# A change to a kernel

A Trainium2 kernel in raw Bass. Each change is traced through the code before it is run; then its result is given, and at the end why.

## The inputs

From the reference program:

~~~python
kernel_name = 'mk_cond_resid_d4_seqx_r4_aca9e0'
~~~

The reference program's inputs, by name, type and shape:

~~~text
x: float32 [64, 64, 512]
itok_B_1_198: int32 [64]
itok_B_0_7: int32 [64]
fside_8xS_0: float32 [8, 64]
L0_cond_weights: float32 [200, 64, 64]
L1_cond_weights: float32 [8, 64, 64]
L2_cond_weights: float32 [8, 64, 64]
L3_cond_Wg: float32 [512, 2048]
L3_cond_Wu: float32 [512, 2048]
L3_cond_Wd: float32 [2048, 512]
L3_cond_Ag: float32 [8, 512, 16]
L3_cond_Bg: float32 [8, 16, 2048]
L3_cond_Au: float32 [8, 512, 16]
L3_cond_Bu: float32 [8, 16, 2048]
L3_cond_Ad: float32 [8, 2048, 16]
L3_cond_Bd: float32 [8, 16, 512]
~~~

## The kernel

This version passes the check below. Parts that the changes do not touch are left out, as marked.

~~~python
from contextlib import ExitStack
import concourse.bass as bass
from concourse import mybir
F32 = mybir.dt.float32
F32R = mybir.dt.float32r
I32 = mybir.dt.int32
U32 = mybir.dt.uint32
ALU = mybir.AluOpType
ACT = mybir.ActivationFunctionType
P = 128
SAMPLES, C, T = 64, 64, 512
ADAPTERS, RANK = 8, 16
HIDDEN = 2048
KC = T // P
BLOCKS = HIDDEN // P
PAIRS = SAMPLES // 2
HALVES = 2
HPAIRS = PAIRS // HALVES
TP = 4
TILES = HPAIRS // TP
TOK = TP * P
STEPS = BLOCKS * TILES
BODY = 2 * TILES
TURNS = STEPS // BODY
CHUNKS = ((0, 512), (512, 1024), (1024, 1536), (1536, 1664))
WCOLS = CHUNKS[-1][1]
GATE, UP, DOWN, ADOWN = (lo for lo, _ in CHUNKS)
NCH = len(CHUNKS)
ACH = 2
ADAPTERS_IN = -1
FIRST_BLOCK = ((), (), (0, 1), (2, 3))
CONV = ACH + NCH * BLOCKS
DB = TP + 1
BCH = 4
BCOLS = BLOCKS * 2 * P // BCH
def cond_resid_kernel(nc, x, subject, adapter, w0_rows, w1_rows, w2_rows, bias_t, w_all, a_all, b_rows, bd_rows, out):
    b_table = nc.dram_tensor("b_table", (2 * P * BLOCKS, 2 * P), F32).ap()
    e_table = nc.dram_tensor("e_table", (ADAPTERS * C, C), F32).ap()
    x3_next = nc.dram_tensor("x3_next", (HPAIRS, P, T), F32).ap()
    with ExitStack() as ctx:
# ... lines 41 to 46 left out
        xt_hi = sb("xt_hi", [P, KC, TILES * TOK], F32R)
        xt_lo = sb("xt_lo", [P, KC, TILES * TOK], F32R)
# ... lines 49 to 52 left out
        w_hi = sb("w_hi", [P, 2, WCOLS], F32R)
        w_lo = sb("w_lo", [P, 2, WCOLS], F32R)
# ... lines 55 to 66 left out
        eb_hi = sb("eb_hi", [P, TP, C], F32R)
        eb_lo = sb("eb_lo", [P, TP, C], F32R)
        eb_raw = sb("eb_raw", [P, TP, C])
        e_sum = sb("e_sum", [P, TP, C])
        ea_one = sb("ea_one", [P, 1, P])
        eb_one = sb("eb_one", [P, 1, C])
# ... lines 73 to 99 left out
        pd = [bank(f"pd{i}") for i in range(2)]
        pv = bank("pv")
        px = bank("px")
        layer_bank = [pd[0], pd[1], px, pv]
# ... lines 104 to 106 left out
        eb_four = [eb_raw[:, :, :], four(acc[:, 15, 0:TP * C]), four(acc[:, 15, TP * C:2 * TP * C]),
                   four(h_hi[:, 1, 0:TP * C].bitcast(F32)), eb_raw[:, :, :]]
# ... lines 109 to 111 left out
        b_parts = [[u[:, part, j * BCOLS:(j + 1) * BCOLS] for part in range(2)] for j in range(2)] \
            + [[xt[:, j, TOK:TOK + BCOLS] for xt in (xt_hi, xt_lo)] for j in range(2)]
# ... lines 114 to 116 left out
        b_in = [sem(f"b_in{i}") for i in range(BCH)]
        bdn_in = sem("bdn_in")
        raw_in = [sem(f"raw_in{c}") for c in range(NCH)]
        b_out = [sem(f"b_out{i}") for i in range(BCH)]
# ... lines 121 to 142 left out
        e_add = sem("e_add")
# ... lines 144 to 153 left out
        xt_done = sem("xt_done")
        a_mm = sem("a_mm")
        ua_hi = sem("ua_hi")
        ua_done = sem("ua_done")
        sel_done = sem("sel_done")
        sel_mm = sem("sel_mm")
        u_done = sem("u_done")
        v_zero = sem("v_zero")
# ... lines 162 to 169 left out
        down_mm = sem("down_mm")
        down_add = sem("down_add")
# ... lines 172 to 179 left out
        def conv(half, blk, c):
            if isinstance(blk, int) and blk == ADAPTERS_IN:
                return CONV * half + NCH + c + 1
            if isinstance(blk, int) and blk == 0:
                return CONV * half + c + 1
            return blk * NCH + (CONV * half + ACH + c + 1)
        def raw_loads(half, blk, c):
            if c >= ACH:
                return blk + (BLOCKS * half + 1)
            if isinstance(blk, int) and blk <= 0:
                return (BLOCKS + 1) * half + (2 if blk == ADAPTERS_IN else 1)
            return blk + ((BLOCKS + 1) * half + 2)
# ... lines 192 to 194 left out
        def adds(n): return n + 1
        def comb(q):
            return q + (TILES + 1 - HPAIRS)
        def layer_in(j, first_half):
            if first_half:
                tail = slice((TILES - 1) * TOK, TILES * TOK)
                return xt_hi[:, j, tail], xt_lo[:, j, tail]
            return xn_hi[:, :], xn_lo[:, :]
        def lows(q):
            if isinstance(q, int) and q < HPAIRS:
                return q // 2 + 1
            return q + (HPAIRS // 2 - HPAIRS + 1)
        ua_parts = [(xn_hi[:, :], xn_lo[:, :]), (ya_hi[:, :], ya_lo[:, :])]
# ... lines 208 to 217 stand in the diff
            def load_raw(half, blk, c):
                lo, hi = CHUNKS[c]
                if not isinstance(blk, int):
                    src = w_all[bass.ds(blk, 1), :, lo:hi].rearrange("a p n -> (a p) n")
                elif blk == ADAPTERS_IN:
                    src = a_all[:, lo:hi]
                else:
                    src = w_all[blk, :, lo:hi]
# ... lines 226 to 231 left out
            def store_b(j):
                sp.wait_ge(b_lo_done, j + 1)
                table = b_table.rearrange("(g p k) n -> g p (k n)", g=2, k=BLOCKS)
                for part in range(2):
                    sp.dma_start(table[part, :, j * BCOLS:(j + 1) * BCOLS],
                                 b_parts[j][part].bitcast(F32)).then_inc(b_out[j], 16)
            def load_xn(q, slot):
                src = (x[2 * q:2 * q + 2] if isinstance(q, int) else x[bass.ds(q * 2, 2)])
# ... lines 240 to 244 left out
            for s in range(2):
                sp.dma_start(bias_src[s * C:(s + 1) * C, :], bias_t).then_inc(ints_in, 16)
# ... lines 247 to 252 left out
            sp.wait_ge(e_add, 1)
            sp.dma_start(e_table.rearrange("(j p) n -> p j n", p=P), e_sum[:, :, :]).then_inc(e_out, 16)
            load_b(2)
            load_b(3)
            for c in range(ACH):
                sp.wait_ge(w_done, conv(0, 0, c))
                load_raw(0, ADAPTERS_IN, c)
# ... lines 260 to 263 left out
            for j in range(1, BCH):
# ... lines 265 to 274 left out
            def store_y(half, t):
                first = 2 * TP * (half * TILES + t)
                sp.wait_ge(y_add, half * HPAIRS + TP * (t + 1))
                sp.dma_start(out[first:first + 2 * TP].rearrange("(q s) c t -> (s c) q t", s=2),
# ... lines 279 to 283 left out
            def after_conversion(half, i, k, last):
                blk = i * 2 + k // TILES
                if isinstance(i, int) and i == 0 and k < TILES:
                    chunks = FIRST_BLOCK[k]
                else:
                    chunks = (k % TILES,)
                for c in chunks:
                    if not last:
                        sp.wait_ge(w_done, conv(half, blk + 1, c))
                        load_raw(half, blk + 2, c)
                    elif half + 1 < HALVES:
                        if k < TILES:
                            sp.wait_ge(w_done, conv(half, blk + 1, c))
                            load_raw(half + 1, 0, c)
                        else:
                            sp.wait_ge(w_done, conv(half + 1, 0, c))
                            load_raw(half + 1, ADAPTERS_IN if c < ACH else 1, c)
            def body(half, i, last):
                for k in range(BODY):
                    blk = i * 2 + (k // TILES)
# ... lines 304 to 314 left out
                    if half == 0 and k % TILES == TILES - 1:
                        slot = k // TILES
                        q = blk + HPAIRS
                        sp.wait_ge(layer_add, q + 1)
                        if isinstance(blk, int):
                            dst = x3_next[blk]
                        else:
                            dst = x3_next[bass.ds(blk, 1)].rearrange("a p t -> (a p) t")
# ... lines 323 to 326 left out
            for half in range(HALVES):
                for c in range(ACH):
                    sp.wait_ge(w_done, conv(half, ADAPTERS_IN, c))
# ... lines 330 to 342 left out
            for j in range(BCH):
                sp.wait_ge(b_out[j], 2 * 16)
            sp.wait_ge(e_out, 16)
        @block.gpsimd
        def _(gp):
            chain = [0]
            def link(ins):
                chain[0] += 1
                ins.then_inc(pool_step, 1)
                gp.wait_ge(pool_step, chain[0])
            gp.iota(p_int[:, 0:1], [[0, 1]], base=0, channel_multiplier=1).then_inc(consts, 1)
            gp.iota(r_int[:, :], [[1, RANK]], base=P, channel_multiplier=-1).then_inc(consts, 1)
            link(gp.memset(ident[:, :], 0.0))
            gp.affine_select(out=ident[:, :], in_=ident[:, :], compare_op=ALU.not_equal, fill=1.0, base=0,
                             pattern=[[-1, P]], channel_multiplier=1).then_inc(consts, 1)
            def wait_before_gather(semaphore, value):
                gp.wait_ge(semaphore, value)
                gp.sem_inc(may_gather, 1)
            def gather_rows(dst, table, rows, semaphore):
                gp.indirect_dma_start(out=dst, out_offset=None, in_=table,
                                      in_offset=bass.IndirectOffsetOnAxis(ap=rows.bitcast(U32), axis=0)
                                      ).then_inc(semaphore, 16)
            def gather_tile(e):
                gp.wait_ge(idx_done, 1)
                gp.wait_ge(e_sum_done, 1)
                for j in range(TP):
                    q = (e - 1) * TP + j
                    gather_rows(ea_four[e][:, j, :], w0_rows, idx_w[:, q, 0:1], e_tile_in[e - 1])
                gp.wait_ge(e_out, 16)
                for j in range(TP):
                    q = (e - 1) * TP + j
                    gather_rows(eb_four[e][:, j, :], e_table, idx_w[:, q, 1:2], e_tile_in[e - 1])
            def gather_b(half, m, parity, slot):
                for j in range(TP):
                    q = half * HPAIRS + (m % TILES) * TP + j
                    gp.indirect_dma_start(
# ... lines 379 to 381 left out
            def comb_in(e):
                gp.wait_ge(e_hi_done, e + 1)
                gp.tensor_tensor(et_lo[:, 0:1, :], em_one[:, :, :], et_hi[:, 0:1, :], ALU.subtract)
                gp.tensor_tensor(eb_lo[:, 0:1, :], eb_one[:, :, :], eb_hi[:, 0:1, :], ALU.subtract
                                 ).then_inc(e_lo_done, 1)
                gp.wait_ge(e_masked, e - 1)
                gp.tensor_tensor(e_sum[:, 0:1, :], ea_one[:, :, 0:C], eb_one[:, :, :], ALU.add
                                 ).then_inc(e_sum_done, 1)
            def comb_out(e):
                gp.wait_ge(bd_hi_done, e)
                gp.tensor_tensor(bd_lo[:, 0:1, :], em_one[:, :, :], bd_hi[:, 0:1, :], ALU.subtract
                                 ).then_inc(bd_done, 1)
            def split_x(q, j, source, first_half):
                hi, lo = layer_in(j, first_half)
                gp.wait_ge(lx_hi, q + 1)
                gp.tensor_tensor(lo, source, hi, ALU.subtract).then_inc(lx_lo_p, 1)
            def next_block(parity, count):
                gp.tensor_scalar(idx_b[:, parity, :], idx_b[:, 1 - parity, :], 1.0, None, ALU.add
                                 ).then_inc(idx_next, 1)
                wait_before_gather(idx_next, count)
            def split_odd(t):
                for j in (1, 3):
                    split_x(t * TP + j, j, acc[:, t * TP + j, :], True)
            def step_lo(slot, n):
                gp.wait_ge(h_hi_done, n + 1)
                gp.tensor_tensor(h_lo[:, slot, :], h[:, :], h_hi[:, slot, :], ALU.subtract
                                 ).then_inc(h_lo_done, 1)
            def half_start(half):
                gp.tensor_copy(idx_b[:, 0, :], idx_b0[:, :]).then_inc(idx_next, 1)
                gp.wait_ge(idx_next, BLOCKS * half + 1)
                if half:
                    gp.wait_ge(up_mm, half * STEPS)
                else:
                    gp.wait_ge(b_out[0], 2 * 16)
                for m in range(2):
                    gather_b(half, m, 0, m)
# ... lines 418 to 423 stand in the diff
                        gp.wait_ge(b_out[j], 2 * 16)
            def early_steps(half):
                for t in range(EARLY):
                    if half == 0 and t + 2 < TILES:
                        split_odd(t + 2)
                    step_lo(t % 2, half * STEPS + t)
                    gp.wait_ge(up_mm, half * STEPS + t + 1)
                    m = t + 2
                    if m == TILES:
# ... lines 433 to 436 left out
            def clear_v(t):
                gp.wait_ge(v_done, t + 1)
                gp.memset(vacc[:, t * TOK:(t + 1) * TOK], 0.0).then_inc(v_zero, 1)
            def pair_work(i, k):
# ... lines 441 to 443 left out
                if c == 0:
                    src = (idx_w[:, q, :] if isinstance(q, int)
                           else idx_w[:, bass.ds(q, 1), :].rearrange("p a b -> p (a b)"))
                    gp.tensor_copy(idx_now[:, :], src).then_inc(pool_step, 1)
                    if not (isinstance(q, int) and q == HPAIRS):
                        gp.wait_ge(e_sum_done, e)
# ... lines 450 to 452 left out
                elif c == 1:
                    comb_in(e)
                elif c == 2:
                    split_x(q, 0, xn[:, slot, :], False)
                    comb_out(e)
            def body(half, i, last, start=0):
                for k in range(start, BODY):
                    n = i * BODY + (half * STEPS + k)
# ... lines 461 to 464 left out
                        if m % TILES == 0:
                            next_block((m // TILES) % 2, i * 2 + (BLOCKS * half + m // TILES + 1))
                        wait_before_gather(up_mm, n + 2)
                        gather_b(half, m, (m // TILES) % 2, m % 2)
                    if half == 0:
# ... lines 470 to 478 stand in the diff
                body(half, 0, False, start=EARLY - 1)
                with gp.Fori(1, TURNS - 1) as i:
                    body(half, i, False)
                body(half, TURNS - 1, True)
        @block.scalar
        def _(act):
            def copy(dst, src):
                return act.activation(dst, src, ACT.Copy)
            def comb_in(e, n):
                act.wait_ge(e_t_done, e + 1)
                if not (isinstance(e, int) and e == 0):
# ... lines 490 to 492 left out
            def comb_out(e, n, layers):
                act.wait_ge(e_masked, e)
                if not (isinstance(layers, int) and layers == 0):
# ... lines 496 to 498 left out
            def split_x(q, j, source, first_half):
                hi, _ = layer_in(j, first_half)
                copy(hi, source).then_inc(lx_hi, 1)
            def w_high(half, blk, c, slot):
                lo, hi = CHUNKS[c]
                act.wait_ge(raw_in[c], raw_loads(half, blk, c) * 16)
                copy(w_hi[:, slot, lo:hi], w_raw[:, lo:hi]).then_inc(w_hi_done, 1)
            def transpose(half, t):
                g = half * TILES + t
                if g == 1:
                    for j in range(2, BCH):
                        act.wait_ge(b_out[j], 2 * 16)
                for c, psum in enumerate(tile_banks(t)[0]):
                    act.wait_ge(tr_mm, g * KC + c + 1)
                    copy(xt_hi[:, c, t * TOK:(t + 1) * TOK], psum[:, :]).then_inc(xt_hi_done, 1)
            def products(half, t):
                g = half * TILES + t
                for m, psum in enumerate(tile_banks(t)[1]):
                    act.wait_ge(a_mm, g * 2 + m + 1)
# ... lines 518 to 521 left out
                    copy(ua_parts[m][0], psum[:, :]).then_inc(ua_hi, 1)
            def opening(events):
                for what, m in events:
                    if what == "comb_in":
                        comb_in(m, TP)
                    elif what == "comb_out" and m:
                        comb_out(m, TP, (m - 1) * TP)
# ... lines 529 to 537 left out
                    elif what == "w":
                        for c in range(ACH if m == ADAPTERS_IN else NCH):
                            w_high(0, m, c, 1 if m == ADAPTERS_IN else 0)
                    elif what == "transpose":
                        transpose(0, m)
                    elif what == "products":
                        products(0, m)
            def step_silu(n, slot):
                act.wait_ge(gate_mm, n + 1)
                act.wait_ge(h_done, hs(n))
                act.activation(silu[:, :], pg[slot][:, :], ACT.Silu).then_inc(silu_done, 1)
            def step_hi(n, slot, first=False):
                act.wait_ge(h_done, hs(n + 1))
                if not first:
                    act.wait_ge(down_mm, downs((n - 1) * DB))
                copy(h_hi[:, slot, :], h[:, :]).then_inc(h_hi_done, 1)
            def v_high(half, t):
                cols = slice(t * TOK, (t + 1) * TOK)
                act.wait_ge(v_masked, half * TILES + t + 1)
                act.wait_ge(up_mm, (half + 1) * STEPS - TILES + t + 1)
                copy(u[:, 0, cols], vacc[:, cols]).then_inc(v_hi_done, 1)
            def pair_work(i, k):
# ... lines 560 to 562 left out
                if c == 1:
                    comb_in(e, 1)
                elif c == 2:
                    if isinstance(q, int) and q == HPAIRS:
# ... lines 567 to 570 left out
                    comb_out(e, 1, q)
            def first_block(half, k):
                for c in FIRST_BLOCK[k]:
                    act.wait_ge(a_mm, 2 * TILES * (half + 1))
                    if half and c >= ACH:
                        act.wait_ge(down_mm, downs(half * STEPS * DB))
# ... lines 577 to 585 stand in the diff
                        comb_in(t + 3, TP)
                    products(half, t + 1)
                    if half == 0 and t + 3 <= TILES:
                        comb_out(t + 3, TP, (t + 2) * TP)
                    first_block(half, t)
                    if half == 0 and t < 2:
                        pair_work(0, t)
            def body(half, i, last, start=0):
                first = isinstance(i, int) and i == 0
                for k in range(start, BODY):
                    n = i * BODY + (half * STEPS + k)
                    c, slot = k % TILES, k // TILES
                    blk = i * 2 + slot
                    if last and k > TILES:
                        v_high(half, k - TILES - 1)
                    if not (last and k == BODY - 1):
                        step_silu(n + 1, (k + 1) % 2)
                        step_hi(n + 1, (k + 1) % 2)
                    if first and slot == 0:
                        if k >= EARLY:
                            first_block(half, k)
                    elif not (last and (slot == 1 and half + 1 == HALVES)):
                        act.wait_ge(down_mm, downs((n - c) * DB))
                        if last and slot == 1:
                            w_high(half + 1, 0, c, 0)
                        else:
                            w_high(half, blk + 1, c, 1 - slot)
                    if half == 0:
                        pair_work(i, k)
            opening(OPENING)
# ... lines 616 to 619 left out
            for half in range(HALVES):
                if half:
                    for c in range(ACH):
                        act.wait_ge(up_mm, half * STEPS)
                        w_high(half, ADAPTERS_IN, c, 1)
                    transpose(half, 0)
                    v_high(half - 1, TILES - 1)
                    products(half, 0)
# ... lines 628 to 634 left out
        def _(dve):
            chain = [0]
            def link(ins):
                chain[0] += 1
                ins.then_inc(dve_step, 1)
                dve.wait_ge(dve_step, chain[0])
            def masked(dst, src, n):
                return dve.tensor_tensor(
                    dst[:, 0:n, :].rearrange("p j (s d) -> p j s d", s=2),
                    src.unsqueeze(2).to_broadcast([P, n, 2, C]),
                    half_mask[:, :].unsqueeze(1).unsqueeze(3).to_broadcast([P, n, 2, C]), ALU.mult)
            def comb_in(e):
# ... lines 647 to 654 left out
                masked(em_four, ea_four[e][:, :, C:2 * C], TP).then_inc(e_t_done, 1)
# ... lines 656 to 661 left out
                dve.tensor_tensor(e_sum[:, :, :], ea_four[e][:, :, 0:C], eb_four[e], ALU.add
# ... lines 663 to 665 left out
                dve.tensor_tensor(eb_lo[:, :, :], eb_four[e], eb_hi[:, :, :], ALU.subtract
                                  ).then_inc(e_lo_done, 1)
            def comb_in_one(e):
                dve.wait_ge(e_in, (e - TILES) * 2 * 16)
                dve.wait_ge(bd_done, e - 1)
                masked(em_one, ea_one[:, :, C:2 * C], 1).then_inc(e_t_done, 1)
# ... lines 672 to 678 stand in the diff
                    masked(em_four if n == TP else em_one, e_sum[:, 0:n, :], n).then_inc(e_masked, 1)
                if isinstance(e, int) and 0 < e <= TILES:
                    dve.wait_ge(bd_hi_done, e)
                    dve.tensor_tensor(bd_lo[:, :, :], em_four, bd_hi[:, :, :], ALU.subtract
                                      ).then_inc(bd_done, 1)
            def w_low(half, blk, c, slot):
                lo, hi = CHUNKS[c]
                dve.wait_ge(w_hi_done, conv(half, blk, c))
                dve.tensor_tensor(w_lo[:, slot, lo:hi], w_raw[:, lo:hi], w_hi[:, slot, lo:hi],
                                  ALU.subtract).then_inc(w_done, 1)
            def add_layer(q, dst, psum, bias_col):
                dve.wait_ge(layer_mm, q + 1)
                dve.scalar_tensor_tensor(out=dst, in0=psum[:, :], scalar=bias_col, in1=dst,
                                         op0=ALU.add, op1=ALU.add).then_inc(layer_add, 1)
            def transpose(half, t):
                g = half * TILES + t
                cols = slice(t * TOK, (t + 1) * TOK)
                for c, psum in enumerate(tile_banks(t)[0]):
                    dve.wait_ge(xt_hi_done, g * KC + c + 1)
                    dve.tensor_tensor(xt_lo[:, c, cols], psum[:, :], xt_hi[:, c, cols], ALU.subtract
                                      ).then_inc(xt_done, 1)
            def products(half, t):
                g = half * TILES + t
                for m, psum in enumerate(tile_banks(t)[1]):
# ... lines 703 to 709 stand in the diff
                    first = 2 * (half * HPAIRS + t * TP + j)
                    if g * TP + j >= 2:
                        dve.wait_ge(sel_mm, g * TP + j - 1)
                    dve.tensor_tensor(
                        sel[:, j % 2],
                        pattern[:, :, :].unsqueeze(2).to_broadcast([P, 2, 2, 4 * RANK]),
                        onehot[:, first:first + 2].unsqueeze(1).unsqueeze(3).to_broadcast([P, 2, 2, 4 * RANK]),
# ... lines 717 to 723 stand in the diff
                if half:
                    dve.wait_ge(bdown_mm, (half - 1) * HPAIRS + TP * (t + 1))
                dve.wait_ge(sel_mm, (g + 1) * TP)
                for m, psum in enumerate(tile_banks(t)[2]):
                    dve.tensor_tensor(
                        u[:, m, t * TOK:(t + 1) * TOK].rearrange("p (j s c) -> p j s c", j=TP, s=2),
                        psum[:, :].rearrange("p (j s c) -> p j s c", j=TP, s=2),
                        half_mask[:, :].unsqueeze(1).unsqueeze(3).to_broadcast([P, TP, 2, C]),
                        ALU.mult).then_inc(u_done, 1)
            def opening(events):
                for what, m in events:
                    if what == "comb_in":
                        comb_in(m)
                    elif what == "comb_out":
                        comb_out(m, TP)
                    elif what == "b":
# ... lines 740 to 742 left out
                        if m == BCH - 1:
                            dve.wait_ge(b_lo_done, BCH)
                            dve.memset(vacc[:, :], 0.0).then_inc(v_zero, 1)
# ... lines 746 to 751 left out
                    elif what == "layer":
# ... lines 753 to 755 left out
                                dve.wait_ge(lx_lo_p, lows(q))
                            add_layer(q, acc[:, q, :], layer_bank[j], bias[:, q:q + 1])
                    elif what == "w":
                        for c in range(ACH if m == ADAPTERS_IN else NCH):
                            w_low(0, m, c, 1 if m == ADAPTERS_IN else 0)
# ... lines 761 to 768 stand in the diff
            link(dve.tensor_scalar(p_int[:, 5:6], p0, 6, None, ALU.logical_shift_right))
            link(dve.tensor_copy(half_mask[:, 1:2], p_int[:, 5:6]))
            link(dve.tensor_scalar(half_mask[:, 0:1], half_mask[:, 1:2], -1.0, 1.0, ALU.mult, ALU.add))
            def numbers():
                dve.tensor_scalar(p_int[:, 1:2], p0, 4, None, ALU.logical_shift_right)
# ... lines 774 to 783 left out
                for s in range(2):
                    rows = slice(s * C, (s + 1) * C)
# ... lines 786 to 789 left out
                dve.tensor_scalar(idx_w[:, :, 0], pair_su[:, :], float(C), p_f[:, 1:2], ALU.mult, ALU.add)
                dve.tensor_scalar(idx_w[:, :, 1], pair_ad[:, :], float(C), p_f[:, 1:2], ALU.mult, ALU.add)
# ... lines 792 to 805 left out
            def step_h(n, slot, first=False):
                dve.wait_ge(up_mm, n + 1)
                dve.wait_ge(silu_done, silus(n + 1))
                if not first:
                    dve.wait_ge(h_lo_done, n)
                dve.tensor_tensor(h[:, :], silu[:, :], pu[slot][:, :], ALU.mult).then_inc(h_done, 1)
            def v_low(half, t):
                cols = slice(t * TOK, (t + 1) * TOK)
                dve.wait_ge(v_hi_done, half * TILES + t + 1)
                dve.tensor_tensor(u[:, 1, cols], vacc[:, cols], u[:, 0, cols], ALU.subtract).then_inc(v_done, 1)
            def v_mask(half, t):
                cols = slice(t * TOK, (t + 1) * TOK)
                first = 2 * (half * HPAIRS + t * TP)
                dve.wait_ge(down_add, adds(((half + 1) * STEPS - TILES + t + 1) * DB))
                v3 = vacc[:, cols].rearrange("p (s c) -> p s c", c=C)
                dve.tensor_tensor(
                    v3, v3, onehot[:, first:first + 2 * TP].unsqueeze(2).to_broadcast([P, 2 * TP, C]),
                    ALU.mult).then_inc(v_masked, 1)
            def finish(half, t):
                for j in range(TP):
# ... lines 826 to 833 stand in the diff
                    else:
                        j = b if b < 2 else b - 1
                        dst, psum = acc[:, t * TP + j, :], pd[j % 2]
                    dve.tensor_tensor(dst, psum[:, :], dst, ALU.add).then_inc(down_add, 1)
            def pair_work(i, k):
# ... lines 839 to 843 left out
                elif c == 2:
                    comb_out(e, 1)
                elif c == 3:
                    dve.wait_ge(lx_lo_p, lows(q))
                    add_layer(q, xn[:, slot, :], px,
                              bias[:, q:q + 1] if isinstance(q, int) else bias[:, bass.ds(q, 1)])
            def early_steps(half):
                for t in range(EARLY):
                    if half == 0:
# ... lines 853 to 869 stand in the diff
                        pair_work(0, t)
            def body(half, i, last, start=0):
                first = isinstance(i, int) and i == 0
                for k in range(start, BODY):
                    n = i * BODY + (half * STEPS + k)
                    c, slot = k % TILES, k // TILES
                    blk = i * 2 + slot
                    if last and k > TILES:
                        v_low(half, k - TILES - 1)
                    if not (last and k == BODY - 1):
                        step_h(n + 1, (k + 1) % 2)
                    if k >= start + (1 if start else 0):
                        add_down(n, c)
                    if last and slot == 1:
                        v_mask(half, c)
                    if first and slot == 0:
# ... lines 886 to 888 left out
                    elif not last or slot == 0:
                        w_low(half, blk + 1, c, 1 - slot)
# ... lines 891 to 896 left out
            opening(OPENING[:2])
            tables()
            opening(OPENING[2:])
            dve.wait_ge(bdn_hi_done, 1)
            dve.tensor_tensor(bdn_lo[:, :], silu[:, :], bdn_hi[:, :], ALU.subtract).then_inc(bdn_done, 1)
            dve.sem_inc(h_done, 1)
            dve.sem_inc(down_add, 1)
            for half in range(HALVES):
                if half:
                    for c in range(ACH):
# ... lines 907 to 914 stand in the diff
                with dve.Fori(1, TURNS - 1) as i:
                    body(half, i, False)
                body(half, TURNS - 1, True)
            v_low(HALVES - 1, TILES - 1)
            finish(HALVES - 1, TILES - 1)
        @block.tensor
        def _(pe):
            def split_product(psum, w_parts, x_parts, chunks=1, close=True, fresh=True):
                done = 0
                for c in range(chunks):
                    for wi, xi in ((0, 0), (0, 1), (1, 0)):
                        ins = pe.matmul(psum, w_parts[wi](c), x_parts[xi](c), start=(fresh and done == 0),
                                        stop=(close and done == 3 * chunks - 1))
                        done += 1
                return ins
# ... lines 930 to 936 stand in the diff
            def layer(q, j, psum, first_half):
                hi, lo = layer_in(j, first_half)
                pe.wait_ge(lx_lo_v if first_half and q % 2 == 0 else lx_lo_p, lows(q))
                split_product(psum[:, :], [lambda c: bd_hi[:, j, :], lambda c: bd_lo[:, j, :]],
                              [lambda c: hi, lambda c: lo]).then_inc(layer_mm, 1)
            def layers(t):
                pe.wait_ge(bd_done, t + 1)
                for j in range(TP):
                    layer(t * TP + j, j, layer_bank[j], True)
            def transpose(half, t):
# ... lines 947 to 951 left out
                for c, psum in enumerate(tile_banks(t)[0]):
                    for j in range(TP):
                        ins = pe.transpose(psum[:, j * P:(j + 1) * P],
                                           acc[:, t * TP + j, c * P:(c + 1) * P], ident[:, :])
                    ins.then_inc(tr_mm, 1)
# ... lines 957 to 974 stand in the diff
                            ins = pe.matmul(psum[:, j * P:(j + 1) * P],
                                            sel[:, j % 2, part].rearrange("p s e -> p (s e)"),
                                            ua_parts[m][part][:, j * P:(j + 1) * P],
                                            start=(part == 0), stop=(part == 1))
                    ins.then_inc(sel_mm, 1)
            def hidden(half, m, n, t, wslot, slot, blk, loads, selections=0):
                psum, base, done = ((pg[slot], GATE, gate_mm), (pu[slot], UP, up_mm))[m]
                cols = slice(t * TOK, (t + 1) * TOK)
                pe.wait_ge(w_done, conv(half, blk, m))
                if not (isinstance(n, int) and n % STEPS == 0):
                    pe.wait_ge(*((silu_done, silus(n - 1)), (h_done, hs(n - 1)))[m])
                split_product(psum[:, :],
                              [lambda c, w=w: w[:, wslot, base + c * P:base + (c + 1) * P] for w in (w_hi, w_lo)],
                              [lambda c, s=s: s[:, c, cols] for s in (xt_hi, xt_lo)],
                              chunks=KC, close=False)
                if m == 0:
                    pe.wait_ge(b_got_in[slot], loads)
                if selections:
                    pe.wait_ge(u_done, selections)
                for j in range(TP):
                    ins = pe.matmul(psum[:, j * P:(j + 1) * P], b_got[:, slot, j, m * P:(m + 1) * P],
# ... lines 996 to 1002 stand in the diff
                    if b == 0:
# ... lines 1004 to 1009 stand in the diff
                                            [lambda c, s=s: s[:, slot, :] for s in (h_hi, h_lo)])
                    else:
                        j = b if b < 2 else b - 1
                        ins = split_product(pd[j % 2][:, :],
# ... lines 1014 to 1019 stand in the diff
                    q = t * TP + j
                    if j >= 2:
                        pe.wait_ge(y_add, half * HPAIRS + q - 1)
                    split_product(pd[q % 2][:, :],
                                  [lambda c, m=m: u[:, m, q * P:(q + 1) * P] for m in range(2)],
                                  [lambda c, w=w: w[:, :] for w in (bdn_hi, bdn_lo)]
                                  ).then_inc(bdown_mm, 1)
            def opening(events):
                for what, m in events:
                    if what == "comb_out":
                        if m:
                            pe.wait_ge(e_add, m)
# ... lines 1032 to 1034 left out
                    elif what == "layer":
# ... lines 1036 to 1038 left out
                    elif what == "products":
                        products(0, m)
                    elif what == "select":
                        select(0, m)
            def early_steps(half):
                g0, n0 = half * TILES, half * STEPS
# ... lines 1045 to 1072 stand in the diff
                if c == 2:
                    pe.wait_ge(layer_add, q)
                    combine(comb(q), 1)
                elif c == 3:
                    pe.wait_ge(e_add, comb(q) + 1)
                    pe.wait_ge(bd_done, comb(q))
                    layer(q, 0, px, False)
            def body(half, i, last, start=0):
                for k in range(start, BODY):
                    n = i * BODY + (half * STEPS + k)
                    slot = k // TILES
                    m = k + 1
                    nxt = (half, n + 1, m % TILES, (m // TILES) % 2, m % 2, i * 2 + m // TILES,
                           i * (BODY * TP * 8) + ((half * STEPS + m) // 2 + 1) * TP * 16,
                           (half * TILES + TILES) * 2 if start and k == start else 0)
                    if not (last and k == BODY - 1):
                        hidden(nxt[0], 0, *nxt[1:])
                        hidden(nxt[0], 1, *nxt[1:])
                    if last and k > TILES + 1:
                        pe.wait_ge(y_add, half * HPAIRS + TP * (k - TILES - 1))
                    if not (start and k == start):
                        down(half, n, slot, k % 2, i * 2 + slot)
                    if last and k > TILES:
                        pe.wait_ge(down_add, adds((n + 1) * DB))
# ... lines 1097 to 1101 left out
            opening(OPENING)
            for half in range(HALVES):
                if half:
                    pe.wait_ge(silu_done, silus(half * STEPS))
                    pe.wait_ge(h_done, hs(half * STEPS))
                    transpose(half, 0)
                    products(half, 0)
                    pe.wait_ge(y_add, half * HPAIRS - TP)
                    finish(half - 1, TILES - 1)
                    select(half, 0)
# ... lines 1112 to 1120 left out
def kernel(x, itok_B_1_198, itok_B_0_7, fside_8xS_0, L0_cond_weights, L1_cond_weights, L2_cond_weights,
# ... lines 1122 to 1128 left out
    def by_block(w):
        return a(w).reshape(KC, P, BLOCKS, P).transpose(2, 1, 0, 3).reshape(BLOCKS, P, KC * P)
    def adapters_in(w):
        return a(w).reshape(ADAPTERS, KC, P, RANK).transpose(2, 1, 0, 3).reshape(P, KC * P)
    def adapters_out(w):
        return a(w).reshape(P, BLOCKS, 1, P)
    def with_transposed(w):
        return np.concatenate([a(w), a(w).transpose(0, 2, 1)], axis=2).reshape(-1, 2 * C)
    arrays = {
# ... lines 1138 to 1142 left out
        "w2_rows": a(L2_cond_weights).reshape(-1, C),
# ... lines 1144 to 1156 left out
    out = nc.dram_tensor("out", (SAMPLES, C, T), F32, kind="ExternalOutput").ap()
# ... lines 1158 to 1160 left out
    return r.results[0]["out"]
~~~

## The check

Each version is built for the chip and then run in the instruction-level simulator with its race detector on. The run must end, and the outputs must be finite and agree with the reference within bounds. A version can fail by a data race, a semaphore race, a deadlock, NaN or inf, wrong values, a read of memory that it has not written, or a refusal by the build. The simulator fills memory that was never written with NaN and refuses most reads of bytes that still belong to an earlier tile.

## Change 1, to the kernel above

~~~diff
--- before.py
+++ after.py
@@ -208,10 +208,12 @@
         def tile_banks(t):
             if t == 0:
                 return pg + pu, pg, pu
-            return [pd[0], pd[1], px, pv], pd, [px, pv]
-        OPENING = (("comb_in", 0), ("comb_out", 0), ("b", 0), ("b", 1), ("w", 0), ("x", 0), ("b", 2), ("b", 3),
-                   ("w", ADAPTERS_IN), ("comb_in", 1), ("comb_out", 1), ("layer", 0), ("x", 1),
-                   ("transpose", 0), ("products", 0), ("comb_in", 2), ("comb_out", 2), ("select", 0))
+            return [px, pv, pd[0], pd[1]], [px, pv], [px, pv]
+        def combination_bank(e):
+            return pd[0] if isinstance(e, int) and 2 < e <= TILES else px
+        OPENING = (("comb_in", 0), ("comb_out", 0), ("b", 0), ("b", 1), ("w", 0), ("x", 0), ("comb_in", 1),
+                   ("w", ADAPTERS_IN), ("comb_out", 1), ("b", 2), ("layer", 0), ("transpose", 0), ("x", 1),
+                   ("b", 3), ("products", 0), ("comb_in", 2), ("comb_out", 2), ("select", 0))
         EARLY = TILES - 1
         @block.sync
         def _(sp):
@@ -418,6 +420,7 @@
                 if half:
                     clear_v(TILES - 1)
                 else:
+                    split_odd(1)
                     gather_tile(3)
                     gather_tile(4)
                     for j in range(1, BCH):
@@ -470,9 +473,9 @@
                         pair_work(i, k)
                         if last and k > TILES:
                             clear_v(k - TILES - 1)
-            for t in range(2):
-                gather_tile(t + 1)
-                split_odd(t)
+            gather_tile(1)
+            split_odd(0)
+            gather_tile(2)
             for half in range(HALVES):
                 half_start(half)
                 early_steps(half)
@@ -577,9 +580,9 @@
                     w_high(half, 1, c, 1)
             def early_steps(half):
                 for t in range(EARLY):
+                    step_silu(half * STEPS + t, t % 2)
                     if half == 0 and t + 2 < TILES:
                         opening((("x", t + 2),))
-                    step_silu(half * STEPS + t, t % 2)
                     transpose(half, t + 1)
                     step_hi(half * STEPS + t, t % 2, first=half * STEPS + t == 0)
                     if half == 0 and t + 3 <= TILES:
@@ -672,7 +675,7 @@
             def comb_out(e, n):
                 dve.wait_ge(e_mm, e + 1)
                 dve.wait_ge(e_sum_done, e + 1)
-                dve.tensor_tensor(e_sum[:, 0:n, :], px[:, 0:n * C].rearrange("p (j d) -> p j d", j=n),
+                dve.tensor_tensor(e_sum[:, 0:n, :], combination_bank(e)[:, 0:n * C].rearrange("p (j d) -> p j d", j=n),
                                   e_sum[:, 0:n, :], ALU.add).then_inc(e_add, 1)
                 if not (isinstance(e, int) and e == 0):
                     dve.wait_ge(e_add, e + 1)
@@ -703,7 +706,6 @@
                     dve.wait_ge(ua_hi, g * 2 + m + 1)
                     dve.tensor_tensor(ua_parts[m][1], psum[:, :], ua_parts[m][0], ALU.subtract
                                       ).then_inc(ua_done, 1)
-                selectors(half, t, (0, 1))
             def selectors(half, t, pairs):
                 g = half * TILES + t
                 for j in pairs:
@@ -717,7 +719,6 @@
                         ALU.mult).then_inc(sel_done, 1)
             def select(half, t):
                 g = half * TILES + t
-                selectors(half, t, (2, 3))
                 if g == 0:
                     for j in range(2):
                         dve.wait_ge(b_out[j], 2 * 16)
@@ -761,8 +762,10 @@
                     elif what == "transpose":
                         transpose(0, m)
                     elif what == "products":
+                        selectors(0, m, (0, 1))
                         products(0, m)
                     elif what == "select":
+                        selectors(0, m, (2, 3))
                         select(0, m)
             dve.wait_ge(consts, 2)
             p0 = p_int[:, 0:1]
@@ -826,8 +829,8 @@
                     q = t * TP + j
                     dve.wait_ge(bdown_mm, half * HPAIRS + q + 1)
                     dve.tensor_tensor(acc[:, q, :], pd[q % 2][:, :], acc[:, q, :], ALU.add).then_inc(y_add, 1)
-            def add_down(n, t):
-                for b in range(DB):
+            def add_down(n, t, results=range(DB)):
+                for b in results:
                     dve.wait_ge(down_mm, downs(n * DB + (b + 1)))
                     if b == 2:
                         dst, psum = vacc[:, t * TOK:(t + 1) * TOK], pv
@@ -853,17 +856,20 @@
                         opening((("layer", t + 1),))
                         if t + 2 < TILES:
                             opening((("x", t + 2),))
+                    step_h(half * STEPS + t, t % 2, first=half * STEPS + t == 0)
                     transpose(half, t + 1)
-                    step_h(half * STEPS + t, t % 2, first=half * STEPS + t == 0)
                     if half == 0 and t + 3 <= TILES:
                         comb_in(t + 3)
+                    selectors(half, t + 1, (0, 1))
                     products(half, t + 1)
+                    if t == 0:
+                        dve.wait_ge(v_zero, 1 + half * TILES)
+                    add_down(half * STEPS + t, t, range(DB - 1))
+                    selectors(half, t + 1, (2, 3))
+                    add_down(half * STEPS + t, t, (DB - 1,))
+                    select(half, t + 1)
                     if half == 0 and t + 3 <= TILES:
                         comb_out(t + 3, TP)
-                    if t == 0:
-                        dve.wait_ge(v_zero, 1 + half * TILES)
-                    add_down(half * STEPS + t, t)
-                    select(half, t + 1)
                     for c in FIRST_BLOCK[t]:
                         w_low(half, 1, c, 1)
                     if half == 0 and t < 2:
@@ -907,8 +913,10 @@
                         w_low(half, ADAPTERS_IN, c, 1)
                     transpose(half, 0)
                     v_low(half - 1, TILES - 1)
+                    selectors(half, 0, (0, 1))
                     products(half, 0)
                     finish(half - 1, TILES - 1)
+                    selectors(half, 0, (2, 3))
                     select(half, 0)
                 early_steps(half)
                 body(half, 0, False, start=EARLY - 1)
@@ -930,7 +938,7 @@
             def combine(e, n):
                 pe.wait_ge(e_lo_done, e + 1)
                 for j in range(n):
-                    ins = split_product(px[:, j * C:(j + 1) * C],
+                    ins = split_product(combination_bank(e)[:, j * C:(j + 1) * C],
                                         [lambda c, w=w: w[:, j, :] for w in (et_hi, et_lo)],
                                         [lambda c, w=w: w[:, j, :] for w in (eb_hi, eb_lo)])
                 ins.then_inc(e_mm, 1)
@@ -957,18 +965,21 @@
             def products(half, t):
                 g = half * TILES + t
                 cols = slice(t * TOK, (t + 1) * TOK)
-                pe.wait_ge(xt_done, (g + 1) * KC)
                 pe.wait_ge(w_done, conv(half, ADAPTERS_IN, ACH - 1))
                 for m, psum in enumerate(tile_banks(t)[1]):
-                    split_product(psum[:, :],
-                                  [lambda c, w=w: w[:, 1, (m * KC + c) * P:(m * KC + c + 1) * P]
-                                   for w in (w_hi, w_lo)],
-                                  [lambda c, s=s: s[:, c, cols] for s in (xt_hi, xt_lo)],
-                                  chunks=KC).then_inc(a_mm, 1)
-            def select(half, t):
+                    for c in range(KC):
+                        if m == 0:
+                            pe.wait_ge(xt_done, g * KC + c + 1)
+                        ins = split_product(psum[:, :],
+                                            [lambda _, w=w: w[:, 1, (m * KC + c) * P:(m * KC + c + 1) * P]
+                                             for w in (w_hi, w_lo)],
+                                            [lambda _, s=s: s[:, c, cols] for s in (xt_hi, xt_lo)],
+                                            fresh=c == 0, close=c == KC - 1)
+                    ins.then_inc(a_mm, 1)
+            def select(half, t, pairs=range(TP)):
                 g = half * TILES + t
                 pe.wait_ge(ua_done, (g + 1) * 2)
-                for j in range(TP):
+                for j in pairs:
                     pe.wait_ge(sel_done, g * TP + j + 1)
                     for m, psum in enumerate(tile_banks(t)[2]):
                         for part in range(2):
@@ -996,7 +1007,7 @@
                                     u[:, m, t * TOK + j * P:t * TOK + (j + 1) * P],
                                     start=False, stop=(j == TP - 1))
                 ins.then_inc(done, 1)
-            def down(half, n, wslot, slot, blk):
+            def down(half, n, wslot, slot, blk, next_tile=None):
                 pe.wait_ge(h_lo_done, n + 1)
                 pe.wait_ge(w_done, conv(half, blk, NCH - 1))
                 for b in range(DB):
@@ -1004,6 +1015,10 @@
                         pe.wait_ge(down_add, adds(n * DB))
                     elif b > 2:
                         pe.wait_ge(down_add, adds(n * DB + (b - 2)))
+                    if next_tile is not None and b == 2:
+                        pe.wait_ge(ua_done, (half * TILES + next_tile + 1) * 2)
+                    if next_tile is not None and b == DB - 1:
+                        select(half, next_tile, range(TP - 2))
                     if b == 2:
                         ins = split_product(pv[:, :],
                                             [lambda c, w=w: w[:, wslot, ADOWN:ADOWN + P] for w in (w_hi, w_lo)],
@@ -1014,6 +1029,8 @@
                                             [lambda c, s=s: s[:, slot, j * P:(j + 1) * P] for s in (h_hi, h_lo)],
                                             [lambda c, w=w: w[:, wslot, DOWN:DOWN + T] for w in (w_hi, w_lo)])
                     ins.then_inc(down_mm, 1)
+                if next_tile is not None:
+                    select(half, next_tile, range(TP - 2, TP))
             def finish(half, t):
                 pe.wait_ge(v_done, half * TILES + t + 1)
                 for j in range(TP):
@@ -1045,28 +1062,21 @@
                 for t in range(EARLY):
                     n = n0 + t
                     step = (half, n, t, 0, t % 2, 0, (n // 2 + 1) * TP * 16, (g0 + t + 1) * 2)
+                    hidden(step[0], 0, *step[1:])
                     if t:
                         pe.wait_ge(down_add, adds(n * DB))
                     if half == 0:
                         if t == 0:
-                            pe.wait_ge(e_add, 3)
                             pe.wait_ge(layer_add, TP)
-                        else:
-                            pe.wait_ge(u_done, (g0 + t + 1) * 2)
+                        pe.wait_ge(e_add, t + 3)
                         layers(t + 1)
-                    hidden(step[0], 0, *step[1:])
+                    hidden(step[0], 1, *step[1:])
                     transpose(half, t + 1)
-                    hidden(step[0], 1, *step[1:])
                     products(half, t + 1)
+                    down(half, n, 0, t % 2, 0, next_tile=t + 1)
                     if half == 0 and t + 3 <= TILES:
-                        pe.wait_ge(e_add, t + 3)
+                        pe.wait_ge(down_add, adds(n * DB + 4))
                         combine(t + 3, TP)
-                    pe.wait_ge(ua_done, (g0 + t + 2) * 2)
-                    down(half, n, 0, t % 2, 0)
-                    if half == 0 and t + 3 <= TILES:
-                        pe.wait_ge(e_add, t + 4)
-                    pe.wait_ge(down_add, adds(n * DB + 3))
-                    select(half, t + 1)
             def pair_work(i, k):
                 c, slot = k % TILES, k // TILES
                 q = i * 2 + (HPAIRS + slot)
~~~

### Trace

1. Hunks in order.
 - `tile_banks(t>0)`: transposes move to px, pv, pd0, pd1 and products to px, pv. `combination_bank` puts combinations 3 and 4 in pd0. OPENING is reordered.
 - Pool: `split_odd(1)` moves into `half_start`, and the order becomes `gather_tile(1)`, `split_odd(0)`, `gather_tile(2)`.
 - ACT: `step_silu` moves ahead of the x split.
 - DVE `comb_out` reads `combination_bank(e)`. `selectors` is taken out of `products` and `select` and called explicitly (sel, sel_done).
 - DVE `add_down` gains `results`. `early_steps` is reordered, with adds 0..3, selectors (2,3), add 4, select, comb_out. Half 1's opening calls the selectors.
 - PE: `combine` uses the new bank. `products` waits on xt_done per chunk with explicit fresh/close. `select` gains `pairs`.
 - PE: `down` gains `next_tile`, with a ua_done wait at b == 2, select pairs 0 and 1 at b == 4, and pairs 2 and 3 after the loop. `early_steps` is reordered, and the waits `down_add, adds(n * DB + 3)` and `ua_done` before down are removed.

2. Products against transposes, t+1 = 1, half 0, g = 1. Chunk 0 of the transpose lies in px and chunk 1 in pv. Does the product into px overwrite transposed data still being read? The first chunk waits `xt_done, g * KC + c + 1` = 5, which DVE raises after reading px. DVE waited for ACT's `xt_hi_done` first, so both readers are finished. The m = 1 product into pv comes after c = 3 has waited for 8. Closed. The group opens once with `fresh=c == 0` and closes once with `close=c == KC - 1`, so the accumulation is intact.

3. Selector counts. At t = 0 DVE calls `selectors(half, 1, (0, 1))`, raising sel_done to 5 and 6, then products, adds 0..3, `selectors(…, (2, 3))` to 7 and 8, add 4, then select. Reuse of sel slot 0 by j = 2 waits `sel_mm, g * TP + j - 1` = 5, which select pair 0 supplies. PE issues pairs 0 and 1 before down result 4. Is there a cycle? DVE's add 3 needs down result 3, which precedes the select on PE, and add 4 follows the selectors. PE's pairs 2 and 3 wait sel_done 7 and 8, which need only add 3 and sel_mm 5 and 6. No cycle.

4. Combination 3 at t = 0. PE waits `adds(n * DB + 4)`, so the add of b = 3 (pd0) is finished before `combine(3, TP)` writes pd0. DVE's `comb_out(3)` follows select(1). At t = 1, PE waits `e_add, t + 3` = 4 before layers(2) rewrites pd0, px and pv. That increment comes from comb_out(3) on DVE, after select(1) has read px and pv. Closed. For combination 4 at t = 1 the pattern is the same, with e_add 5 at t = 2.

5. Down at t = 0, n = 0, half 0, next_tile = 1. Product m = 1 lies in pv and down result 2 also goes to pv. `if next_tile is not None and b == 2` waits ua_done for (0+1+1)*2 = 4, so DVE and ACT have read px and pv. Result 0 into pd0 and result 1 into pd1 follow all xt_done waits. Closed.

6. Next, the select placed inside down. Banks per result from `add_down`: b = 0 pd0, b = 1 pd1, b = 2 pv, b = 3 pd0, b = 4 pd1. At b = 4, PE waits `down_add, adds(n * DB + (b - 2))` = adds(2) = 3. The first unit is the initial `dve.sem_inc(down_add, 1)`, so two adds are complete: b = 0 and b = 1. Then `select(half, next_tile, range(TP - 2))` runs with banks `tile_banks(1)[2]` = [px, pv]. For m = 1 it writes `psum[:, j * P:(j + 1) * P]` in pv with `start=(part == 0)`.

7. Does anything make DVE's third add, `dst, psum = vacc[…], pv`, finish before that write?
 - select waits `ua_done` 4, which precedes add_down on DVE.
 - It waits `sel_done` 5 and 6 from `selectors(half, t + 1, (0, 1))`, issued before `products` and so also before the adds.
 - The b = 3 wait is adds(1), weaker still.
 - DVE's own wait `down_mm, downs(n * DB + 3)` orders PE's result 2 before the read, not the read before the later write.
 - The second select's sel_done 7 does follow add 3, but pairs 0 and 1 have been issued by then.
 So nothing orders the pv read with the pv write. The removed `pe.wait_ge(down_add, adds(n * DB + 3))` stood between all of down and all of select, and covered this read.

8. Could timing hide it? PE passes the adds(2) wait when add 1 completes, and add 2, a 512-column read of pv, is the next DVE instruction. Pair 0's px matmuls are only 128 columns each, then pv is written. The Trainium skill's PSUM page says the hardware does not arbitrate a TensorE write with a VectorE read in one bank and quadrant: it raises PSUM_COLLISION and reads may be wrong. Overlap is therefore likely as well as unordered. The same happens at t = 1 and t = 2, and in half 1.

9. Remaining places, briefly. DVE `step_h` before `transpose` needs up_mm, and PE issues hidden 1 before the transpose; closed. ACT's `step_silu` needs gate_mm from hidden 0, which comes before layers, and layers(t+1) needs x splits of tile t+1 made one iteration earlier (or in the opening and `half_start`). Closed. `split_odd(1)` waits lx_hi from opening ("x", 1), which does not depend on the later Pool gathers. Closed. Half 1 calls selectors (0,1) and (2,3) explicitly around `finish`, so sel_done counts stay whole. Body calls of `down` leave `next_tile=None` and are unchanged.

10. Weighing. No cycle was found, and banks and operands are legal. The fault is the select of pairs 0 and 1 into pv while DVE's add of down result 2 still may read pv, first reachable at half 0, t = 0. The forecast is a data race on PSUM bank pv, ahead of any wrong value in vacc that it would cause.

Verdict before the run: it fails with a data race (chance of passing: 5 in 100).

### Result

The version failed with a data race.

~~~text
PsumBankConflict: PSUM bank conflict (core 0): PE WRITE(pv) and the earlier DVE READ(pv) both use PSUM bank 6, partitions 0-31, and nothing orders them: the earlier instruction is DVE instruction #115 and engine PE is only synchronized with DVE instructions through #114.
Prior Instruction I-2649 : DVE TensorTensor wait:S[down_mm]>=4 out=[dt.float32@vacc_set:[[2048, 128], [1, 512]]] in=[dt.float32@pv_set:[[512, 128], [1, 512]], dt.float32@vacc_set:[[2048, 128], [1, 512]]] op=AluOpType.add  update:S[down_add]++1
Current Instruction I-4354 :  PE Matmult out=[dt.float32@pv_set:[[512, 128], [1, 128]]] in=[dt.float32r@ya_hi_set:[[512, 128], [1, 128]], dt.float32r@sel_set:[[512, 128], [1, 128]]] start_tensor_calc=True stop_tensor_calc=False tile_size=(128, 128) tile_position=(0, 0) 
Prior Instruction Traceback:
  File 
~~~

## Trying a fix

Steps 6 and 7 found this. The DVE read waiting `down_mm` >= 4 is likely result b = 2, instruction #115; PE is ordered only through #114, result b = 1. The `ya_hi` write is the m = 1 matmul of `select` into `pv`. PE must wait for three adds first.

~~~diff
--- before.py
+++ after.py
@@ -1019,4 +1019,5 @@
                         pe.wait_ge(ua_done, (half * TILES + next_tile + 1) * 2)
                     if next_tile is not None and b == DB - 1:
+                        pe.wait_ge(down_add, adds(n * DB + 3))
                         select(half, next_tile, range(TP - 2))
                     if b == 2:
~~~

The wait adds(n * DB + 3) covers DVE's add of result 2, the last reader of pv, before select pairs 0 and 1 write that bank, for every early tile in both halves. No cycle appears: that add needs only result 2, already issued, and earlier DVE work; selectors (0, 1) precede it. The partial interleaving stays. The remaining risk is a second fault behind left-out lines, such as an operand buffer reused too early by the reordered combinations or splits. Chance of passing: 85 in 100.

The patched version passed the check.

The run confirms that the added wait ends the reported conflict and brings no deadlock in the simulator; the patched version was not run on a chip. It cures the fault and keeps the select inside `down`. It gives up some allowed overlap: the `px` matmul of pair 0 now also waits for the `pv` add. A wait inside `select`, just before its first matmul with m = 1, would also serve.

## Why change 1 failed

A semaphore wait must separate a VectorE read of a PSUM bank from a later TensorE write to the same bank and 32-partition quadrant. The rule comes from the message and from the skill's PSUM page, by which the reader can get wrong data. On a chip the sums in `vacc` could therefore be wrong; this was not run there. Before the change, `select` came after all of `down` and after a wait that included this read.

The trace in hindsight. The forecast was right. Steps 6 and 7 decided it, and they hold. Step 8's view that overlap is likely is a timing guess that the message does not test. Step 9 on the x splits rests partly on left-out opening lines. The failing run does not settle the closed doubts of steps 3 and 4, because it stopped at this pair. The patched version's pass supports them, in the simulator.

To carry over. When PE work that writes a PSUM bank is moved into the middle of a sequence using the same bank, recount the waits at the new place, and check that they include every earlier access by another engine to the same bank and quadrant.
